# A change to a kernel

A Trainium2 kernel in raw Bass. Each change is traced through the code before it is run; then its result is given, and at the end why.

## The inputs

From the reference program:

~~~python
kernel_name = 'mk_sandwich_d1_jaxref_r4_2019e7'
~~~

The reference program's inputs, by name, type and shape:

~~~text
L0_attn_x: float32 [4, 1024, 512]
L0_attn_w_qkv: float32 [1536, 512]
L0_attn_b_qkv: float32 [1536]
L0_attn_w_out: float32 [512, 512]
L0_attn_b_out: float32 [512]
L0_ffn_router_weight: float32 [8, 512]
L0_ffn_gate_up_proj: float32 [8, 704, 512]
L0_ffn_down_proj: float32 [8, 512, 352]
L0_ffn_sh_gate_w: float32 [1408, 512]
L0_ffn_sh_up_w: float32 [1408, 512]
L0_ffn_sh_down_w: float32 [512, 1408]
L0_ffn_shared_gate_w: float32 [1, 512]
~~~

## The kernel

This version passes the check below. Parts that the changes do not touch are left out, as marked.

~~~python
import itertools
import math
from contextlib import ExitStack
import numpy as np
import concourse.bass as bass
from concourse import mybir
ALU = mybir.AluOpType
ACT = mybir.ActivationFunctionType
F32 = mybir.dt.float32
F32R = mybir.dt.float32r
I32 = mybir.dt.int32
AX = mybir.AxisListType
P = 128
D = 512
KT = D // P
HEADS, HD = 16, 32
GH = P // HD
G = HEADS // GH
TOK = 512
NC = TOK // P
NB = 8
SEQ = 1024
NCH = NB * NC
E, I_MOE, I_SH = 8, 352, 1408
NT = I_SH // P
NF = NB * NT
R = E + 1
EPS = 1e-5
RSQRT_GUESS = float(0x5F3759DF)
UNIT = 768
WGU, WDN = 2, 3
RAW = 3
NW = 16
WAS = 4
WAR = 2 * KT
RWW = KT * R
RWPAD = P - 2 * R
GT = 256
NG = (2 * NB * TOK + E * (GT - 1)) // GT
SUB = GT // P
SHORT = (8, 17, 26, 35)
SUBS = [1 if g in SHORT else SUB for g in range(NG)]
GROUP = [g for g in range(NG) for s in range(SUBS[g])]
PART = [s for g in range(NG) for s in range(SUBS[g])]
FULLS = [sum(n == SUB for n in SUBS[:g]) for g in range(NG + 1)]
NJ = len(GROUP)
NZ = NG // 3
ZROWS = NG * GT // NZ
GU = 2 * I_MOE
DT = 3
DROWS = (P, P, I_MOE - 2 * P)
XG = 8
SPLITS_PER_STEP = 4
FW = 16
LEAD = 8
FINALS_FROM, FINALS_TO = 4, 4
LAST = (NB - 1) * NC
FINAL_GROUPS = [range(q, min(q + 2 * NC, LAST)) for q in range(0, LAST, 2 * NC)] + [range(q, q + 2) for q in range(LAST, NCH, 2)]
FINAL_OF = {q: i for i, group in enumerate(FINAL_GROUPS) for q in group}
DX = D + 2
NY = 4
BEFORE = 7
INTERLEAVED = 62
BETWEEN_BLOCKS = 16
PERIOD, FILL_FROM = 44, 60
F_MOE = BEFORE * NT
PLACES = {
    "xin": (-24, -23.77, -23.55, -23.52,),
    "N1A": (1.77,),
    "N1B": (3,),
    "N1": (3.48, 4, 5.45, 6.45,),
    "T1": (5.2, 6.53, 7.2, 8.2,),
    "wa": (7.18, 7.36, 7.54, 7.72, 10.45, 10.01, 12.45, 13.45, 14.45, 15.45, 16.45, 18.77, 23.15, 23.3, 23.45, 23.2,),
    "QK": (10, 11, 12, 13.15, 14, 15, 16, 16.71,),
    "xr": (24, 24.3, 44.45, 44.67,),
    "Z": (16.22, 18.45, 20.6, 21.3, 25.39, 26.39, 28.54, 28.94, 33.63, 33.94, 36.79, 37.49, 41.99, 43.47, 44.92, 45.69,),
    "KT": (18, 27.12, 35.35, 42.69,),
    "S": (19, 20, 22.82, 23.75, 27.39, 27.94, 30.85, 30.94, 35.49, 36.49, 38.49, 39.49, 43.69, 44.69, 46.69, 47.69,),
    "V": (21.15, 21.85, 23.3, 23.85,),
    "IP": (22.07, 24.69, 29.48, 32.03, 37.88, 40.58, 46.23, 48.78,),
    "ST": (25, 32.53, 41.49, 49.32,),
    "OUT": (29.18, 35.39, 43.94, 50.69,),
    "LO": (36.6, 51,),
    "LN": (37.92, 53.57,),
    "L": (38.45, 53.52,),
    "LX": (39.49, 54.8,),
    "x1o": (39.67, 41.23, 52.1, 54.3,),
    "T2": (41.6, 42.6, 56, 56.74,),
    "xto": (58.7,),
    "R1": (58,),
    "R2": (59.41,),
    "SM1": (59.42,),
    "SM2": (60.46,),
    "SM3": (61.11,),
    "SM4": (62.49,),
    "CM": (62.12,),
    "RK": (64.43,),
    "sc": (59.36,),
    "PG": (66.47,),
    "W": (),
    "ws": (),
}
OPENING = {
    "xin": (0, 0, 0, 0,),
    "wa": (0, 0.1, 0.2, 0.3, 0.4, 0.5, 0.6, 0.7, 11, 12, 13, 14, 17, 18, 19, 20,),
    "W": (3.07, 3.17, 7.17, 8.17, 10.88, 11.32, 13.32, 14.32, 15.32, 16.32, 17.32, 18.17, 23.02, 23.17, 23.32, 23.47,),
    "ws": (3.07, 3.17, 7.17, 8.17, 10.88, 11.32, 13.32, 14.32, 15.32, 16.32, 17.32, 18.17, 23.02, 23.17, 23.32, 23.47,),
    "N1A": (1.77,),
    "N1B": (3,),
    "N1": (2.61, 3.16, 4.61, 5.61,),
    "T1": (4.47, 5.8, 6.47, 6.59,),
    "QK": (10.32, 11.32, 12.32, 13.47, 14.32, 15.32, 16.32, 17.03,),
    "Z": (16.22, 18.45, 20.6, 21.3, 25.39, 26.39, 28.54, 28.94, 34.49, 34.8, 37.65, 38.35, 42.17, 43.65, 45.1, 45.87,),
    "KT": (18, 27.12, 37.13, 42.87,),
    "S": (19, 20, 22, 23.75, 27.39, 27.94, 30.85, 30.94, 36.35, 37.35, 39.35, 40.35, 43.87, 44.87, 46.87, 47.87,),
    "V": (21.15, 21.85, 23.3, 23.85,),
    "IP": (21.6, 24.6, 29.39, 31.94, 39.04, 41.35, 46.32, 48.87,),
    "ST": (25, 32.94, 42.35, 49.87,),
    "OUT": (28.27, 35.39, 44.8, 50.87,),
}
ARGS = {"Z": (NC, G), "S": (NC, G), "IP": (NC, 2)}
def attention_offsets(a):
    s = []
    for kind, places in PLACES.items():
        if a == 0:
            places = OPENING.get(kind, places)
        if a == 0 and kind == "xto":
            continue
        shape = ARGS.get(kind, (len(places),) if len(places) > 1 else ())
        for args, at in zip(itertools.product(*(range(n) for n in shape)), places):
            s.append((at, (kind, a, *args)))
    if a == 0:
        for i in range(NZ):
            s.append((20 + 8 * (i // G) + i % G, ("zf", a, i)))
    return s
def ffn_parts(n):
    first = [("GA", n)]
    second = [("UP", n), ("SI", n)]
    third = []
    f, t = divmod(n, NT)
    if n % F_MOE:
        first.insert(0, ("HH", n - 1))
        first.insert(1, ("HL", n - 1))
    if n + 1 < NF:
        first.insert(0, ("SPL", n + 1, 0))
        second.insert(0, ("SPL", n + 1, 1))
        for half in range(2):
            u = 2 * (n + 1) + half + RAW
            if u < 2 * NF:
                (first, second)[half].insert(1, ("raw", u))
    if n % F_MOE:
        third += ffn_down(n - 1)
    if t == 0 and n != F_MOE:
        if f:
            first.insert(0, ("xti", f))
    return [first, second, third]
def ffn_last(n):
    return [("HH", n), ("HL", n)] + ffn_down(n)
def ffn_down(n):
    f, t = divmod(n, NT)
    out = [("DN", n)]
    if t == NT - 1:
        for c in range(NC):
            out += [("EV", f, c), ("sho", f, c)]
    return out
def split_plan():
    queue = [(kind, g, n) for g in range(1, NG) for kind, count in (("WG", KT), ("WD", DT)) for n in range(count)]
# ... lines 168 to 182 left out
    def split():
        if splits:
            kind, g, n = splits.pop(0)
            out.append((kind, g, n))
            if kind == "WG" and n == KT - 1 and g + 2 < NG:
                out.append(("rgu", g + 2))
            if kind == "WD" and n == DT - 1 and g + 1 < NG:
                out.append(("rdn", g + 1))
# ... lines 191 to 209 left out
SPLIT_PLAN = split_plan()
def final_chunk(q):
    return [("FX", q), ("fo", q)]
PASSES = {"T1": 2, "QK": 12, "V": 12, "KT": 2, "S": 4, "IP": 6, "ST": 4, "OUT": 12, "T2": 2, "R1": 12, "R2": 2, "RK": 1,
          "GA": 12, "UP": 12, "DN": 12}
def passes(pieces):
    return sum(PASSES.get(p[0], 0) for p in pieces)
def schedule():
# ... lines 218 to 261 left out
    cut = ends.index(("EV", BEFORE - 1, 2))
    start, tail = moe_step(0), moe_step(NJ)
# ... lines 264 to 266 left out
    after = [part for n in range(F_MOE, NF) for part in ffn_parts(n)]
    seq += tail[:1] + after[0] + tail[1:]
    after[0] = []
    queue = []
# ... lines 271 to 279 left out
    for i, part in enumerate(after):
        seq += [p for p in part if p[0] not in ("EV", "sho")]
        upto = max(0, (i - FINALS_FROM + 1) * len(queue) // (len(after) - FINALS_FROM - FINALS_TO))
        for p in queue[given:upto]:
            seq += p
        given = max(given, upto)
    for p in ffn_last(NF - 1):
        if p[0] not in ("EV", "sho"):
            seq += [p]
    for i, group in enumerate(FINAL_GROUPS):
        if group[0] >= LAST:
            seq += [("FA", q) for q in group] + [("FR", i)]
    for q in range(LAST, NCH):
        seq += [("FX", q), ("FY", q), ("fz", q)]
    return seq
PIECES = schedule()
PARTS = {"N1A": "V", "N1B": "V", "N1": "A", "W": "AV", "T1": "PAV", "QK": "PA", "V": "PV", "KT": "PV", "Z": "A", "S": "PV",
         "IP": "PAV", "ST": "PV", "OUT": "PV", "LO": "V", "LN": "A", "L": "V", "LX": "A", "T2": "PAV", "R1": "PA", "R2": "PV",
         "SM1": "AV", "SM2": "V", "SM3": "V", "SM4": "V", "CM": "V", "RK": "PV", "PG": "V", "SP": "V",
         "SPL": "AV", "GA": "P", "UP": "P", "SI": "AV", "HH": "A", "HL": "V", "DN": "P", "EV": "A",
         "WG": "AV", "WD": "AV", "GU": "P", "HT": "PAV", "XT": "PAV", "MS": "AV", "MD": "PA",
         "FA": "V", "FR": "V", "FX": "A", "FY": "V",
         "zf": "G", "xin": "S", "xr": "S", "ws": "S", "x1o": "G", "xto": "G", "sc": "G", "sho": "G", "xg": "G", "rgu": "G", "rdn": "G",
         "wa": "S", "raw": "S", "xti": "S", "yo": "G", "fl": "S", "fx": "S", "fz": "S", "fo": "G"}
ORDER = {e: [p for p in PIECES if e in PARTS[p[0]]] for e in "PAVSG"}
PLACE = {e: {p: i + 1 for i, p in enumerate(ORDER[e])} for e in "PAV"}
BANKED = [p for p in ORDER["P"] if p[0] in
          ("T1", "QK", "V", "KT", "S", "IP", "ST", "OUT", "T2", "R1", "R2", "RK")]
ALONE = sum(p in BANKED for p in ORDER["P"][:ORDER["P"].index(("GA", 0))])
BANK = {p: i % 8 if i < ALONE else 6 + i % 2 for i, p in enumerate(BANKED)}
def bank_before(piece):
    i = BANKED.index(piece)
    return next((p for p in reversed(BANKED[:i]) if BANK[p] == BANK[piece]), None)
def last_alone(bank):
    return next(p for p in reversed(BANKED[:ALONE]) if BANK[p] == bank)
def done(engine, *piece):
    return PLACE[engine][piece]
R_THR = 0
R_LE = R_THR + 16
R_GIDX = R_LE + E * E
R_PCOL = R_GIDX + NG
R_CODE = R_PCOL + 1
R_TRI = R_CODE + NG
R_SUM = R_TRI + P
R_W = R_SUM + R
def build(nc, x, w_att, w_ffn, w_gu, w_dn, w_router, b_qk, b_v, b_out, t_mask, t_dq, t_dk, t_lam, t_blk, t_ident,
# ... lines 326 to 328 left out
    xt_d = nc.dram_tensor("xt_scratch", [NB, 2, P, KT * TOK], F32, kind="Internal").ap()
    acc_d = nc.dram_tensor("ffn_out", [NB * TOK + GT, D], F32, kind="Internal").ap()
    ws_d = nc.dram_tensor("att_w_split", [NW, 2, P, D], F32, kind="Internal").ap()
    xs_d = nc.dram_tensor("x1_normed_by_expert", [NG * GT, DX], F32, kind="Internal").ap()
    wgu_d = w_gu.rearrange("e p n -> (e p) n")
    wdn_d = w_dn.rearrange("e p n -> (e p) n")
    with ExitStack() as ctx:
        def sb(name, shape, dt=F32, scope=ctx):
            return scope.enter_context(nc.sbuf_tensor(name, [P] + shape, dt))
        def sem(name):
            return ctx.enter_context(nc.semaphore(name))
# ... lines 340 to 346 left out
        ids = sb("token_id", [NCH + SUB], I32)
# ... lines 348 to 360 left out
        def ffn_small(scope, tag):
            hid = sb("hidden" + tag, [TOK], scope=scope)
            return (hid, hid, sb("hidden_hi" + tag, [TOK], F32R, scope=scope),
                    sb("hidden_lo" + tag, [TOK], F32R, scope=scope))
        phase1 = ExitStack()
# ... lines 366 to 377 left out
        wa_lo = sb("att_w_lo", [WAS, D], F32R, scope=phase1)
        xin = sb("x_in", [NC, D], scope=phase1)
        nst = sb("x_stats", [NC, 6], scope=phase1)
        nmv = sb("x_mean_var", [NC, 2], scope=phase1)
        nvs = sb("x_var_scaled", [4, NC], scope=phase1)
        nrstd, nrtmp = sb("x_rstd", [NC], scope=phase1), sb("x_rstd_tmp", [NC], scope=phase1)
        nshift = sb("x_shift", [NC], scope=phase1)
        pst, pmv = sb("pair_stats", [2, 6], scope=phase1), sb("pair_mean_var", [2, 2], scope=phase1)
        pvs, prtmp = sb("pair_var_scaled", [4, 2], scope=phase1), sb("pair_rstd_tmp", [2], scope=phase1)
        orstd, oshift = sb("projected_rstd", [2], scope=phase1), sb("projected_shift", [2], scope=phase1)
        lrstd, lshift = sb("x1_rstd", [2], scope=phase1), sb("x1_shift", [2], scope=phase1)
        xn2 = sb("x1_normed", [NC, DX], scope=phase1)
        xa_hi = sb("x_normedT_hi", [KT, TOK], F32R, scope=phase1)
        xa_lo = sb("x_normedT_lo", [KT, TOK], F32R, scope=phase1)
        xs_hi = sb("xT_staged_hi", [KT, TOK], F32R, scope=phase1)
        xs_lo = sb("xT_staged_lo", [KT, TOK], F32R, scope=phase1)
        qT = sb("qT", [G, TOK], scope=phase1)
        kT = sb("kT", [G, TOK], scope=phase1)
        v = sb("v", [NC, D], scope=phase1)
        qz = sb("q_one_head", [2, GH, P], scope=phase1)
        qd = sb("q_decayed", [G, P], scope=phase1)
        kd = sb("k_decayed", [D], scope=phase1)
# ... lines 400 to 412 left out
        before = sb("chosen_before", [NC + 1, E], scope=phase1)
        posE = sb("pos_by_expert", [NC, E], scope=phase1)
        posT = sb("pos_masked", [2, NC, E], scope=phase1)
        cnt, pages, new, cum, page_end, page_base, away, fresh, had, had_end = (sb(n, [E], scope=phase1) for n in (
            "count", "pages", "pages_new", "pages_cum", "page_end", "page_base", "page_away", "page_fresh", "pages_had",
            "pages_had_end"))
        total = sb("pages_total", [1], scope=phase1)
        owner, owner_new, later = (sb(n, [NG], scope=phase1) for n in ("page_owner", "page_owner_new", "page_later"))
        above = sb("count_above", [E, 16], scope=phase1)
        upto_new = sb("pages_new_upto", [E, E], scope=phase1)
        past = sb("page_past", [NG, E], scope=phase1)
        rw_raw = xn2[:, 1, 0:RWW].rearrange("p (k r) -> p k r", r=R)
        unused_row = [xn2[:, 2 + i, :] for i in range(SUB)]
        raw_flat = raw[:, :, :].rearrange("p r u -> p (r u)")
        def wa_raw(u):
            i = u % WAR
            if i < KT:
                return raw_flat[:, i * D:(i + 1) * D]
            return (shs if i < KT + 2 else o)[:, i % 2, :]
        phase1.close()
        phase2 = ExitStack()
        sgm = sb("moe_silu", [2, I_MOE], scope=phase2)
# ... lines 435 to 437 left out
        y = sb("moe_y", [NY, D], scope=phase2)
        xg = sb("moe_x", [XG, DX], scope=phase2)
        mx_hi = sb("moe_xT_hi", [2, KT, P], F32R, scope=phase2)
        mx_lo = sb("moe_xT_lo", [2, KT, P], F32R, scope=phase2)
        rgu = sb("moe_gu_raw", [2, KT * GU], scope=phase2)
        rdn = sb("moe_dn_raw", [DT * D], scope=phase2)
        gu_hi = sb("moe_gu_hi", [2, KT, GU], F32R, scope=phase2)
        gu_lo = sb("moe_gu_lo", [2, KT, GU], F32R, scope=phase2)
# ... lines 446 to 454 left out
        fvs = sb("fin_var_scaled", [4, NCH], scope=phase3)
        frstd, frtmp = sb("fin_rstd", [NCH], scope=phase3), sb("fin_rstd_tmp", [NCH], scope=phase3)
        fshift = sb("fin_shift", [NCH], scope=phase3)
        phase3.close()
        ps = ctx.enter_context(nc.psum_tensor("banks", [P, 8, D], F32))
# ... lines 460 to 463 left out
        mxt, mht = ps[:, 6, :], ps[:, 7, 0:DT * P]
        const_in, late_in = sem("const_in"), sem("late_const_in")
        const_v, const_a, const_p = sem("const_v"), sem("const_a"), sem("const_p")
        p_piece, a_piece, v_piece = sem("pe_piece"), sem("act_piece"), sem("dve_piece")
        v_step = sem("dve_step")
        x_in = [sem(f"x_in{i}") for i in range(NC)]
        xr_in = [sem(f"x_residual_in{i}") for i in range(2)]
        wr_in = [sem(f"att_w_raw_in{i}") for i in range(WAR)]
        ws_out = [sem(f"att_w_split_out{i}") for i in range(WAS)]
        wa_in = [sem(f"att_w_in{i}") for i in range(WAS)]
        x1_out = [sem(f"x1_out{i}") for i in range(2)]
        xt_out = sem("xT_out")
        xt_in = [sem(f"xT_in{k}") for k in range(KT)]
        xt_used = sem("xT_used")
        xs_zero, acc_zero, unused_id = sem("x1_by_expert_zero"), sem("ffn_out_zero"), sem("unused_row_id")
        second_weight = sem("second_weight")
        xs_out = [sem(f"x1_by_expert_out{i}") for i in range(NC)]
        sh_out = [sem(f"shared_out{i}") for i in range(2)]
        raw_in = [sem(f"raw_in{i}") for i in range(RAW)]
        xg_in = [sem(f"moe_x_in{i}") for i in range(XG)]
        rgu_in = [sem(f"moe_gu_in{i}") for i in range(2)]
        rdn_in = sem("moe_dn_in")
        y_out = [sem(f"moe_y_added{i}") for i in range(SUB)]
        fin_in = [sem(f"fin_in{i}") for i in range(FW)]
        fx1_in = [sem(f"fin_x1_in{c}") for c in range(NC)]
        last_down, last_stored = sem("last_down"), sem("last_stored")
        out_stored = [sem(f"out_stored{i}") for i in range(FW)]
        N_CONST, N_LATE = 3, 11
        def small(n):
            return small1 if n < F_MOE else small3
        def added(j):
            return y_out[PART[j]], 16 * ((FULLS if PART[j] else range(NG))[GROUP[j]] + 1)
        def pool_piece(pool, kind, *args):
            if kind == "zf":
                a, i = args
                pool.wait_ge(p_piece, done("P", "S", a, *divmod(i, G)))
                if i == 0:
                    pool.wait_ge(const_p, SUB)
                    pool.wait_ge(unused_id, SUB)
                    tail = acc_d[(NB - 1) * TOK:, :].rearrange("(n p) d -> p n d", p=P)
                    pool.dma_start(out=tail, in_=unused_row[0][:, 0:D].unsqueeze(1).to_broadcast([P, NC + SUB, D])).then_inc(acc_zero, 16)
                rows = xs_d[i * ZROWS:(i + 1) * ZROWS, :].rearrange("(n s p) d -> s p n d", p=P, s=SUB)
                for k in range(SUB):
                    pool.dma_start(out=rows[k], in_=unused_row[k].unsqueeze(1).to_broadcast([P, ZROWS // GT, DX])
                                   ).then_inc(xs_zero, 16)
            elif kind == "x1o":
                a, c = args
                pool.wait_ge(v_piece, done("V", "L", a, c // 2))
                pool.dma_start(out=out_d[NC * a + c], in_=x1[:, c % 2, :]).then_inc(x1_out[c % 2], 16)
            elif kind == "xto":
                a, = args
                pool.wait_ge(v_piece, done("V", "T2", a, NC - 1))
                pool.dma_start(out=xt_d[a, 0], in_=xs_hi[:, :, :].rearrange("p k t -> p (k t)").bitcast(F32)).then_inc(xt_out, 16)
                pool.dma_start(out=xt_d[a, 1], in_=xs_lo[:, :, :].rearrange("p k t -> p (k t)").bitcast(F32)).then_inc(xt_out, 16)
            elif kind == "sc":
                a, = args
                pool.wait_ge(v_piece, max(done("V", "RK", a), done("V", "SM4", a)))
                if a == 0:
                    pool.wait_ge(xs_zero, 16 * SUB * NZ)
                for k in range(2):
                    for c in range(NC):
                        pool.indirect_dma_start(
                            out=xs_d[:, :], out_offset=bass.IndirectOffsetOnAxis(ap=posi[:, NC * a + c, k:k + 1], axis=0),
                            in_=xn2[:, c, :], in_offset=None).then_inc(xs_out[c], 16)
                    if k == 0:
                        for c in range(NC):
                            pool.wait_ge(xs_out[c], 32 * a + 16)
                        pool.tensor_copy(xn2[:, :, D], cw2[:, :]).then_inc(second_weight, 1)
                        pool.wait_ge(second_weight, a + 1)
            elif kind == "sho":
                f, c = args
                pool.wait_ge(a_piece, done("A", "EV", f, c))
                pool.dma_start(out=acc_d[(NC * f + c) * P:(NC * f + c + 1) * P, :], in_=shs[:, c % 2, :]).then_inc(sh_out[c % 2], 16)
            elif kind == "xg":
                j, = args
                if j >= XG:
                    pool.wait_ge(*added(j - XG))
                pool.indirect_dma_start(
                    out=xg[:, j % XG, :], out_offset=None, in_=xs_d[:, :],
                    in_offset=bass.IndirectOffsetOnAxis(ap=xidx[:, GROUP[j], PART[j]:PART[j] + 1], axis=0)).then_inc(xg_in[j % XG], 16)
            elif kind == "rgu":
                g, = args
                if g == 0:
                    pool.wait_ge(a_piece, done("A", "SM1", NB - 1))
                    pool.wait_ge(xt_out, 32 * (NB - 1))
                    for c in range(NC):
                        pool.wait_ge(xs_out[c], 32 * NB)
                    for i in range(2):
                        pool.wait_ge(x1_out[i], 16 * NCH // 2)
                    pool.wait_ge(v_piece, done("V", "SP", 5))
                if g >= 2:
# ... lines 555 to 565 left out
            elif kind == "yo":
# ... lines 567 to 572 left out
                if j == 0:
                    pool.wait_ge(acc_zero, 16)
                    for i in range(2):
                        pool.wait_ge(sh_out[i], 16 * BEFORE * NC // 2)
# ... lines 577 to 585 left out
        def last_use(a, u):
            if u < 0:
                a, u = a - 1, u + NW
            return ("QK", a, u) if u < 8 else ("V" if u < 12 else "OUT", a, NC - 1)
        def w_landed(a, u):
            return 32 * ((a - 1) * (NW // WAS) + u // WAS + 1)
        def sp_piece(sp, kind, *args):
            if kind == "xin":
                a, c = args
                if a:
                    sp.wait_ge(p_piece, done("P", "T1", a - 1, c))
                sp.dma_start(out=xin[:, c, :], in_=x_d[a, c]).then_inc(x_in[c], 16)
            elif kind == "xr":
                a, c = args
                n = a * (NC // 2) + c // 2
                if n:
                    sp.wait_ge(x1_out[c % 2], 16 * n)
                    sp.wait_ge(a_piece, done("A", "LX", *divmod(n - 1, 2)))
                sp.dma_start(out=x1[:, c % 2, :], in_=x_d[a, c]).then_inc(xr_in[c % 2], 16)
            elif kind == "wa":
# ... lines 606 to 629 left out
            elif kind == "xti":
                f, = args
                sp.wait_ge(xt_out, 32 * f)
                for k in range(KT):
# ... lines 634 to 637 left out
                    for i, dst in ((0, xt_hi), (1, xt_lo)):
                        sp.dma_start(out=dst[:, k, :].bitcast(F32),
                                     in_=xt_d[f, i][:, k * TOK:(k + 1) * TOK]).then_inc(xt_in[k], 16)
            elif kind == "fl":
                q, = args
# ... lines 643 to 649 left out
            elif kind == "fx":
                c, = args
                if c == 0:
                    for i in range(2):
                        sp.wait_ge(x1_out[i], 16 * NCH // 2)
                sp.dma_start(out=fx1[:, c, :], in_=out_d[LAST + c]).then_inc(fx1_in[c], 16)
            elif kind == "fz":
# ... lines 657 to 659 left out
        def fin_in_count(q):
            return 16 * (q // FW + 1)
        def three(pe, out_ap, l_hi, l_lo, r_hi, r_lo, start, stop):
            pe.matmul(out_ap, l_hi, r_hi, start=start, stop=False)
            pe.matmul(out_ap, l_hi, r_lo, start=False, stop=False)
            return pe.matmul(out_ap, l_lo, r_hi, start=False, stop=stop)
        def bank_of(piece):
            return ps[:, BANK[piece], :]
        def pe_evicted(pe, old):
            if "A" in PARTS[old[0]]:
                pe.wait_ge(a_piece, done("A", *old))
            if "V" in PARTS[old[0]]:
                pe.wait_ge(v_piece, done("V", *old))
        def pe_bank(pe, piece):
            old = bank_before(piece)
            if old:
                pe_evicted(pe, old)
            return bank_of(piece)
        def x1T(a):
            return (xs_hi, xs_lo) if a else (xt_hi, xt_lo)
        def pe_attention(pe, piece):
            kind, a, *args = piece
            b = pe_bank(pe, piece)
            if kind in ("T1", "T2"):
                c, = args
                pe.wait_ge(a_piece, done("A", "N1", a, c) if kind == "T1" else done("A", "LX", a, c // 2))
                normed = xn2[:, c, 0:D] if kind == "T2" else xin[:, c, :]
                for k in range(KT):
# ... lines 688 to 742 left out
            elif kind == "OUT":
                c, = args
                if c == 0:
# ... lines 746 to 748 left out
                    else:
                        pe.wait_ge(v_piece, done("V", "W", a, 15))
                pe.wait_ge(v_piece, done("V", "IP", a, c, 1))
                for k in range(KT):
                    mm = three(pe, b, oT_hi[:, k, :], oT_lo[:, k, :], wa_hi[:, k, :], wa_lo[:, k, :],
                               k == 0, k == KT - 1)
            elif kind == "R1":
                pe.wait_ge(v_piece, done("V", "T2", a, NC - 1))
                for k in range(KT):
                    both = rw[:, k * 2 * R:k * 2 * R + P]
                    pe.matmul(b, both, x1T(a)[0][:, k, :], start=k == 0, stop=False)
                    mm = pe.matmul(b, both, x1T(a)[1][:, k, :], start=False, stop=k == KT - 1)
            elif kind == "R2":
                pe.wait_ge(a_piece, done("A", "R1", a))
                for c in range(NC):
                    mm = pe.matmul(b[:, c * R:(c + 1) * R], lgT[0:2 * R, c * P:(c + 1) * P],
                                   route[0:2 * R, R_SUM:R_SUM + R],
                                   start=True, stop=True)
            elif kind == "RK":
                pe.wait_ge(v_piece, done("V", "CM", a))
                pe.matmul(b[:, 0:(NC + 1) * E], ones[:, :], before[:, :, :].rearrange("p c e -> p (c e)"),
                          start=True, stop=False)
# ... lines 771 to 773 left out
        def pe_ffn(pe, kind, n):
            f, t = divmod(n, NT)
            if kind in ("GA", "UP"):
# ... lines 777 to 788 left out
                for k in range(KT):
# ... lines 790 to 792 left out
                    elif kind == "GA" and t == 0 and k == 0:
                        pe.wait_ge(v_piece, done("V", "T2", 0, NC - 1))
                    mm = three(pe, dst, wgu_hi[:, n % WGU, ks], wgu_lo[:, n % WGU, ks],
                               xt_hi[:, k, :], xt_lo[:, k, :], k == 0, k == KT - 1)
# ... lines 797 to 858 left out
        def chunked(b):
            return b.rearrange("p (k t) -> p k t", t=P)
        def act_attention(act, piece):
            kind, a, *args = piece
            if "P" in PARTS[kind]:
                b = bank_of(piece)
                act.wait_ge(p_piece, done("P", *piece))
            if kind in ("T1", "T2"):
                c, = args
                if a > (kind == "T2") and c == 0:
                    act.wait_ge(p_piece, done("P", *(("V", a - 1, NC - 1) if kind == "T1" else ("R1", a - 1))))
                    if kind == "T2":
                        act.wait_ge(xt_out, 32 * (a - 1))
                op = act.copy((xa_hi if kind == "T1" else x1T(a)[0])[:, :, c * P:(c + 1) * P], chunked(b))
            elif kind == "N1":
                c, = args
                act.wait_ge(v_piece, done("V", "N1B", a))
                op = act.activation(xin[:, c, :], xin[:, c, :], ACT.Identity, bias=nshift[:, c:c + 1],
                                    scale=nrstd[:, c:c + 1])
            elif kind == "LN":
                h, = args
                act.wait_ge(v_piece, done("V", "LO", a, h))
                for i in range(2):
                    op = act.activation(o[:, i, :], o[:, i, :], ACT.Identity, bias=oshift[:, i:i + 1],
                                        scale=orstd[:, i:i + 1])
            elif kind == "LX":
                h, = args
                act.wait_ge(v_piece, done("V", "L", a, h))
                if (a, h) == (0, 1):
                    act.wait_ge(acc_zero, 16)
                    act.wait_ge(xs_zero, 16 * SUB * NZ)
                for i in range(2):
                    if a:
                        act.wait_ge(xs_out[2 * h + i], 32 * a)
                    op = act.activation(xn2[:, 2 * h + i, 0:D], x1[:, i, :], ACT.Identity, bias=lshift[:, i:i + 1],
                                        scale=lrstd[:, i:i + 1])
            elif kind == "W":
                u, = args
                act.wait_ge(wr_in[u % WAR], 16 * (u // WAR + 1))
                if u >= WAS:
# ... lines 899 to 917 left out
            elif kind == "IP":
                c, half = args
                if half == 0 and c > 0:
                    act.wait_ge(p_piece, done("P", "OUT", a, c - 1))
                elif half == 0 and a:
                    act.wait_ge(p_piece, done("P", "OUT", a - 1, NC - 1))
                op = act.copy(oT_hi[:, 2 * half:2 * half + 2, :], chunked(b[:, 0:2 * P]))
            elif kind == "R1":
                op = act.copy(lgT[0:2 * R, :], b[0:2 * R, :])
            elif kind == "SM1":
                act.wait_ge(v_piece, done("V", "SM1", a))
                act.activation(sm["z"][:, :, :], lg[:, :, E:R], ACT.Exp, scale=-1.0)
                op = act.activation(sm["e"][:, :, :], sm["d"][:, :, :], ACT.Exp)
# ... lines 931 to 957 left out
        def act_evict(act, f, c):
            q = NC * f + c
            act.wait_ge(p_piece, done("P", "DN", f * NT + NT - 1))
            if q >= 2:
                act.wait_ge(sh_out[c % 2], 16 * (q // 2))
            act.wait_ge(v_piece, done("V", "SM4", f))
            act.activation(shs[:, c % 2, :], acc[:, c, :], ACT.Copy, scale=sig[:, q:q + 1]).then_inc(a_piece, 1)
        def act_moe(act, kind, i, *args):
# ... lines 966 to 998 left out
        def act_final(act, q):
            act.wait_ge(v_piece, done("V", "FR", FINAL_OF[q]))
            act.activation(fsh[:, q, :], fsh[:, q, :], ACT.Identity, bias=fshift[:, q:q + 1],
                           scale=frstd[:, q:q + 1]).then_inc(a_piece, 1)
        steps = [0]
        def chain(ve, op):
            steps[0] += 1
            op.then_inc(v_step, 1)
            ve.wait_ge(v_step, steps[0])
# ... lines 1008 to 1021 left out
        def normalisers(ve, mean_var, n, vs, y_, t, shift):
            rsqrt(ve, mean_var[:, :, 1], n, vs, y_, t)
            return ve.scalar_tensor_tensor(out=shift, in0=mean_var[:, :, 0], scalar=-1.0, in1=y_, op0=ALU.mult,
                                           op1=ALU.mult)
        def pair_stats(ve, src):
            for i in range(2):
                op = ve.bn_stats(pst[:, i, :], src[:, i, :])
            chain(ve, op)
            for i in range(2):
                op = ve.bn_aggr(pmv[:, i, :], pst[:, i, :])
            chain(ve, op)
        def wide(t):
            return t.to_broadcast([P, NC, E])
        def first_of_largest(ve, src, largest, onehot):
            chain(ve, ve.tensor_reduce(sm[largest][:, :, :], sm[src][:, :, :], AX.X, ALU.max))
            chain(ve, ve.tensor_tensor(sm["oh"][:, :, :], sm[src][:, :, :], wide(sm[largest][:, :, :]), ALU.is_equal))
            chain(ve, ve.tensor_tensor(sm["key"][:, :, :], sm["oh"][:, :, :],
                                       rank[:, :].unsqueeze(1).to_broadcast([P, NC, E]), ALU.mult))
            chain(ve, ve.tensor_reduce(sm["km"][:, :, :], sm["key"][:, :, :], AX.X, ALU.max))
            return ve.tensor_tensor(onehot, sm["key"][:, :, :], wide(sm["km"][:, :, :]), ALU.is_equal)
        def dve_short_pages(ve, stage):
# ... lines 1043 to 1050 left out
            def over(t):
                return t.unsqueeze(1).to_broadcast([P, NG, NG])
            def down(t):
                return t.unsqueeze(2).to_broadcast([P, NG, NG])
            if stage == 0:
                ve.wait_ge(v_piece, done("V", "PG", NB - 1))
                ve.tensor_scalar(page, gidx, 1.0 / GT, None, ALU.mult)
                ve.tensor_scalar(last_page[:, :], had_end[:, :], -float(GT), None, ALU.add)
# ... lines 1059 to 1097 left out
        def dve_attention(ve, piece):
# ... lines 1099 to 1107 left out
            elif kind == "N1B":
                ve.wait_ge(v_piece, done("V", "N1A", a))
                for c in range(NC):
                    op = ve.bn_aggr(nmv[:, c, :], nst[:, c, :])
# ... lines 1112 to 1126 left out
            elif kind == "V":
                if a:
                    ve.wait_ge(p_piece, done("P", "ST", a - 1, args[0]))
                op = ve.tensor_tensor(v[:, args[0], :], b, bv[:, :], ALU.add)
            elif kind == "KT":
# ... lines 1132 to 1155 left out
            elif kind == "LO":
                h, = args
                ve.wait_ge(v_piece, done("V", "OUT", a, 2 * h + 1))
                pair_stats(ve, o)
                op = normalisers(ve, pmv, 2, pvs[:, :, :], orstd[:, :], prtmp[:, :], oshift[:, :])
            elif kind == "L":
                h, = args
                n = 2 * a + h
                ve.wait_ge(a_piece, done("A", "LN", a, h))
                for i in range(2):
                    ve.wait_ge(xr_in[i], 16 * (n + 1))
# ... lines 1167 to 1169 left out
                if n:
                    ve.wait_ge(a_piece, done("A", "LX", *divmod(n - 1, 2)))
                op = normalisers(ve, pmv, 2, pvs[:, :, :], lrstd[:, :], prtmp[:, :], lshift[:, :])
            elif kind == "R2":
                op = ve.tensor_copy(lg[:, :, :], b[:, 0:NC * R].rearrange("p (c r) -> p c r", r=R))
            elif kind == "SM1":
                ve.wait_ge(v_piece, done("V", "R2", a))
                l8 = lg[:, :, 0:E]
                chain(ve, ve.tensor_reduce(sm["max"][:, :, :], l8, AX.X, ALU.max))
                op = ve.tensor_tensor(sm["d"][:, :, :], l8, wide(sm["max"][:, :, :]), ALU.subtract)
            elif kind == "SM2":
                ve.wait_ge(a_piece, done("A", "SM1", a))
                chain(ve, ve.tensor_reduce(sm["sum"][:, :, :], sm["e"][:, :, :], AX.X, ALU.add))
                chain(ve, ve.reciprocal(sm["rcp"][:, :, :], sm["sum"][:, :, :]))
                chain(ve, ve.tensor_tensor(sm["p"][:, :, :], sm["e"][:, :, :], wide(sm["rcp"][:, :, :]), ALU.mult))
                op = first_of_largest(ve, "p", "m1", oh[0][:, :, :])
            elif kind == "SM3":
                ve.wait_ge(v_piece, done("V", "SM2", a))
                chain(ve, ve.scalar_tensor_tensor(out=sm["d"][:, :, :], in0=oh[0][:, :, :], scalar=-4.0,
                                                  in1=sm["p"][:, :, :], op0=ALU.mult, op1=ALU.add))
                op = first_of_largest(ve, "d", "m2", oh[1][:, :, :])
            elif kind == "SM4":
                ve.wait_ge(v_piece, done("V", "SM3", a))
                chain(ve, ve.tensor_tensor(sm["s"][:, :, :], sm["m1"][:, :, :], sm["m2"][:, :, :], ALU.add))
                chain(ve, ve.reciprocal(sm["rs"][:, :, :], sm["s"][:, :, :]))
# ... lines 1195 to 1199 left out
            elif kind == "CM":
                ve.wait_ge(v_piece, done("V", "SM3", a))
                ve.tensor_tensor(chosen[:, :, :], oh[0][:, :, :], oh[1][:, :, :], ALU.add)
                if a:
# ... lines 1204 to 1240 left out
            elif kind == "PG":
                gidx = route[:, R_GIDX:R_GIDX + NG]
                pcol = route[:, R_PCOL:R_PCOL + 1]
                ve.wait_ge(v_piece, done("V", "RK", a))
                ve.tensor_scalar(later[:, :], gidx, total[:, 0:1], None, ALU.is_ge)
                ve.tensor_tensor(past[:, :, :], gidx.unsqueeze(2).to_broadcast([P, NG, E]),
# ... lines 1247 to 1300 left out
        def dve_final(ve, kind, i):
# ... lines 1302 to 1312 left out
            elif kind == "FR":
# ... lines 1314 to 1318 left out
                chain(ve, op)
                rsqrt(ve, fmv[:, own, 1], len(group), fvs[:, :, own], frstd[:, own], frtmp[:, own])
                op = ve.scalar_tensor_tensor(out=fshift[:, own], in0=fmv[:, own, 0], scalar=-1.0, in1=frstd[:, own],
                                             op0=ALU.mult, op1=ALU.mult)
# ... lines 1323 to 1328 left out
        ATT = ("N1A", "N1B", "N1", "W", "T1", "QK", "V", "KT", "Z", "S", "IP", "ST", "OUT", "LO", "LN", "L", "LX", "T2", "R1", "R2",
               "SM1", "SM2", "SM3", "SM4", "CM", "RK", "PG")
        FFN = ("SPL", "GA", "UP", "SI", "HH", "HL", "DN")
        MOE = ("WG", "WD", "GU", "HT", "XT", "MS", "MD")
        @block.sync
        def _(sp):
            for p in ORDER["S"]:
                sp_piece(sp, *p)
            for i in range(FW):
                sp.wait_ge(out_stored[i], 16 * len(range(i, LAST, FW)))
            sp.wait_ge(last_stored, 16 * NC)
        @block.gpsimd
        def _(pool):
            for i in range(SUB):
                pool.memset(unused_row[i], 0.0).then_inc(const_p, 1)
            pool.wait_ge(wr_in[WAR - 1], 16)
            pool.dma_start(out=xn2[:, 1, 0:RWW + RWPAD], in_=w_router).then_inc(late_in, 16)
            pool.dma_start(out=bv[:, :], in_=b_v.partition_broadcast(P)).then_inc(late_in, 16)
            pool.dma_start(out=bo[:, :], in_=b_out.partition_broadcast(P)).then_inc(late_in, 16)
            for dst, src in ((mask, t_mask), (dq, t_dq), (dk, t_dk), (lam, t_lam), (blk, t_blk), (rank, t_rank),
                             (route, t_route), (ids, t_ids)):
                pool.dma_start(out=dst[tuple([slice(None)] * len(dst.shape))], in_=src).then_inc(late_in, 16)
            for p in ORDER["G"]:
                pool_piece(pool, *p)
        @block.tensor
        def _(pe):
            pe.wait_ge(const_in, 16 * N_CONST)
            for p in ORDER["P"]:
                if p == ("R1", 0):
                    pe.wait_ge(const_v, 8)
                    pe.wait_ge(const_a, 1)
                if p[0] in ATT:
                    pe_attention(pe, p)
                elif p[0] in FFN:
                    pe_ffn(pe, *p)
                else:
                    pe_moe(pe, *p)
        @block.scalar
        def _(act):
            for dst, src in ((newton, t_newton), (ident, t_ident), (bqk, b_qk)):
                act.dma_start(out=dst[:, :], in_=src).then_inc(const_in, 16)
            act.wait_ge(const_v, 7)
            act.activation(qT[:, 0, 0:1], ones[:, 0:1], ACT.Identity, bias=ones[:, 0:1], scale=ones[:, 0:1])
            for p in ORDER["A"]:
                if p == ("QK", 0, 0):
                    act.wait_ge(const_in, 16 * N_CONST)
                elif p == ("LN", 0, 0):
                    act.wait_ge(late_in, 16 * N_LATE)
                    act.copy(rw[:, KT * 2 * R:], xn2[:, 1, RWW:RWW + RWPAD])
                    act.copy(rw_halves[:, :, 0, :], rw_raw).then_inc(const_a, 1)
                if p[0] in ATT:
                    act_attention(act, p)
                elif p[0] in FFN:
                    act_ffn(act, *p)
                elif p[0] in MOE:
                    act_moe(act, *p)
                elif p[0] == "EV":
                    act_evict(act, *p[1:])
                else:
                    act_final(act, *p[1:])
        @block.vector
        def _(ve):
            ve.memset(qz[:, :, :, :], 0.0).then_inc(const_v, 1)
            ve.memset(state[:, :, :], 0.0).then_inc(const_v, 1)
            ve.memset(ones[:, :], 1.0).then_inc(const_v, 1)
            for t in (had, had_end, total, owner):
                ve.memset(t[:, :], 0.0).then_inc(const_v, 1)
            late = next(p for p in ORDER["V"] if p[0] in ("V", "KT"))
            for p in ORDER["V"]:
                if p == ("N1B", 0):
                    ve.wait_ge(const_in, 16 * N_CONST)
                elif p == late:
                    ve.wait_ge(late_in, 16 * N_LATE)
                    ve.wait_ge(const_p, SUB)
                    for i in range(SUB):
                        ve.tensor_copy(unused_row[i][:, D + 1:DX].bitcast(I32), ids[:, NCH + i:NCH + i + 1]).then_inc(unused_id, 1)
                elif p == ("L", 0, 0):
                    ve.wait_ge(const_a, 1)
                    ve.tensor_tensor(rw_halves[:, :, 1, :], rw_raw, rw_halves[:, :, 0, :].bitcast(F32), ALU.subtract).then_inc(const_v, 1)
                if p[0] == "SP":
                    dve_short_pages(ve, p[1])
                elif p[0] in ATT:
                    dve_attention(ve, p)
                elif p[0] in FFN:
                    dve_ffn(ve, *p)
                elif p[0] in MOE:
                    dve_moe(ve, *p)
                else:
                    dve_final(ve, *p)
def decay_tables():
# ... lines 1419 to 1429 left out
    return {
# ... lines 1431 to 1436 left out
        "rank": np.tile(np.arange(E, 0, -1, dtype=f), (P, 1)),
        "newton": np.tile(np.array([64, -64, -16, -4], f), (P, 1)),
# ... lines 1439 to 1453 left out
def kernel(L0_attn_x, L0_attn_w_qkv, L0_attn_b_qkv, L0_attn_w_out, L0_attn_b_out, L0_ffn_router_weight,
# ... lines 1455 to 1458 left out
    A = np.asarray
# ... lines 1460 to 1463 left out
    def stationary(w):
        return w.reshape(NT, P, KT, P).transpose(0, 3, 2, 1).reshape(NT, P, D)
# ... lines 1466 to 1486 left out
    args = {n: nc.dram_tensor(n, list(a.shape), mybir.dt.from_np(a.dtype), kind="ExternalInput").ap()
            for n, a in arrays.items()}
    out = nc.dram_tensor("out", [NB * TOK, D], F32, kind="ExternalOutput").ap()
# ... lines 1490 to 1493 left out
~~~

## The check

Each version is built for the chip and then run in the instruction-level simulator with its race detector on. The run must end, and the outputs must be finite and agree with the reference within bounds. A version can fail by a data race, a semaphore race, a deadlock, NaN or inf, wrong values, a read of memory that it has not written, or a refusal by the build. The simulator fills memory that was never written with NaN and refuses most reads of bytes that still belong to an earlier tile.

## Change 1, to the kernel above

~~~diff
--- before.py
+++ after.py
@@ -44,12 +44,13 @@
 PART = [s for g in range(NG) for s in range(SUBS[g])]
 FULLS = [sum(n == SUB for n in SUBS[:g]) for g in range(NG + 1)]
 NJ = len(GROUP)
-NZ = NG // 3
-ZROWS = NG * GT // NZ
+PAGES = [min(NG, ((a + 1) * 2 * TOK + E * (GT - 1)) // GT) for a in range(NB)]
+FILLS = [range(q, min(q + 3, PAGES[0])) for q in range(0, PAGES[0], 3)]
 GU = 2 * I_MOE
 DT = 3
 DROWS = (P, P, I_MOE - 2 * P)
 XG = 8
+FILL_AT = 28
 SPLITS_PER_STEP = 4
 FW = 16
 LEAD = 8
@@ -130,8 +131,11 @@
         for args, at in zip(itertools.product(*(range(n) for n in shape)), places):
             s.append((at, (kind, a, *args)))
     if a == 0:
-        for i in range(NZ):
-            s.append((20 + 8 * (i // G) + i % G, ("zf", a, i)))
+        for i in range(len(FILLS)):
+            s.append((20 + 4 * i, ("zf", a, i)))
+    else:
+        for i in range(PAGES[a] - PAGES[a - 1]):
+            s.append((FILL_AT + 4 * i, ("zl", a, i)))
     return s
 def ffn_parts(n):
     first = [("GA", n)]
@@ -299,7 +303,7 @@
          "SPL": "AV", "GA": "P", "UP": "P", "SI": "AV", "HH": "A", "HL": "V", "DN": "P", "EV": "A",
          "WG": "AV", "WD": "AV", "GU": "P", "HT": "PAV", "XT": "PAV", "MS": "AV", "MD": "PA",
          "FA": "V", "FR": "V", "FX": "A", "FY": "V",
-         "zf": "G", "xin": "S", "xr": "S", "ws": "S", "x1o": "G", "xto": "G", "sc": "G", "sho": "G", "xg": "G", "rgu": "G", "rdn": "G",
+         "zf": "G", "zl": "G", "xin": "S", "xr": "S", "ws": "S", "x1o": "G", "xto": "G", "sc": "G", "sho": "G", "xg": "G", "rgu": "G", "rdn": "G",
          "wa": "S", "raw": "S", "xti": "S", "yo": "G", "fl": "S", "fx": "S", "fz": "S", "fo": "G"}
 ORDER = {e: [p for p in PIECES if e in PARTS[p[0]]] for e in "PAVSG"}
 PLACE = {e: {p: i + 1 for i, p in enumerate(ORDER[e])} for e in "PAV"}
@@ -387,6 +391,7 @@
         orstd, oshift = sb("projected_rstd", [2], scope=phase1), sb("projected_shift", [2], scope=phase1)
         lrstd, lshift = sb("x1_rstd", [2], scope=phase1), sb("x1_shift", [2], scope=phase1)
         xn2 = sb("x1_normed", [NC, DX], scope=phase1)
+        unused_row = sb("unused_row", [DX], scope=phase1)
         xa_hi = sb("x_normedT_hi", [KT, TOK], F32R, scope=phase1)
         xa_lo = sb("x_normedT_lo", [KT, TOK], F32R, scope=phase1)
         xs_hi = sb("xT_staged_hi", [KT, TOK], F32R, scope=phase1)
@@ -422,7 +427,6 @@
         upto_new = sb("pages_new_upto", [E, E], scope=phase1)
         past = sb("page_past", [NG, E], scope=phase1)
         rw_raw = xn2[:, 1, 0:RWW].rearrange("p (k r) -> p k r", r=R)
-        unused_row = [xn2[:, 2 + i, :] for i in range(SUB)]
         raw_flat = raw[:, :, :].rearrange("p r u -> p (r u)")
         def wa_raw(u):
             i = u % WAR
@@ -475,7 +479,7 @@
         xt_out = sem("xT_out")
         xt_in = [sem(f"xT_in{k}") for k in range(KT)]
         xt_used = sem("xT_used")
-        xs_zero, acc_zero, unused_id = sem("x1_by_expert_zero"), sem("ffn_out_zero"), sem("unused_row_id")
+        xs_filled, xs_filled_later, acc_zero, unused_id = sem("x1_by_expert_filled"), sem("x1_by_expert_filled_later"), sem("ffn_out_zero"), sem("unused_row_id")
         second_weight = sem("second_weight")
         xs_out = [sem(f"x1_by_expert_out{i}") for i in range(NC)]
         sh_out = [sem(f"shared_out{i}") for i in range(2)]
@@ -493,19 +497,22 @@
             return small1 if n < F_MOE else small3
         def added(j):
             return y_out[PART[j]], 16 * ((FULLS if PART[j] else range(NG))[GROUP[j]] + 1)
+        def fill_pages(pool, first, count, signal):
+            rows = xs_d[first * GT:(first + count) * GT, :].rearrange("(n p) d -> p n d", p=P)
+            pool.dma_start(out=rows, in_=unused_row[:, :].unsqueeze(1).to_broadcast([P, count * SUB, DX])).then_inc(signal, 16)
         def pool_piece(pool, kind, *args):
             if kind == "zf":
                 a, i = args
                 pool.wait_ge(p_piece, done("P", "S", a, *divmod(i, G)))
                 if i == 0:
-                    pool.wait_ge(const_p, SUB)
-                    pool.wait_ge(unused_id, SUB)
+                    pool.wait_ge(const_p, 1)
+                    pool.wait_ge(unused_id, 1)
                     tail = acc_d[(NB - 1) * TOK:, :].rearrange("(n p) d -> p n d", p=P)
-                    pool.dma_start(out=tail, in_=unused_row[0][:, 0:D].unsqueeze(1).to_broadcast([P, NC + SUB, D])).then_inc(acc_zero, 16)
-                rows = xs_d[i * ZROWS:(i + 1) * ZROWS, :].rearrange("(n s p) d -> s p n d", p=P, s=SUB)
-                for k in range(SUB):
-                    pool.dma_start(out=rows[k], in_=unused_row[k].unsqueeze(1).to_broadcast([P, ZROWS // GT, DX])
-                                   ).then_inc(xs_zero, 16)
+                    pool.dma_start(out=tail, in_=unused_row[:, 0:D].unsqueeze(1).to_broadcast([P, NC + SUB, D])).then_inc(acc_zero, 16)
+                fill_pages(pool, FILLS[i][0], len(FILLS[i]), xs_filled)
+            elif kind == "zl":
+                a, i = args
+                fill_pages(pool, PAGES[a - 1] + i, 1, xs_filled_later)
             elif kind == "x1o":
                 a, c = args
                 pool.wait_ge(v_piece, done("V", "L", a, c // 2))
@@ -519,7 +526,9 @@
                 a, = args
                 pool.wait_ge(v_piece, max(done("V", "RK", a), done("V", "SM4", a)))
                 if a == 0:
-                    pool.wait_ge(xs_zero, 16 * SUB * NZ)
+                    pool.wait_ge(xs_filled, 16 * len(FILLS))
+                else:
+                    pool.wait_ge(xs_filled_later, 16 * (PAGES[a] - PAGES[0]))
                 for k in range(2):
                     for c in range(NC):
                         pool.indirect_dma_start(
@@ -884,9 +893,6 @@
             elif kind == "LX":
                 h, = args
                 act.wait_ge(v_piece, done("V", "L", a, h))
-                if (a, h) == (0, 1):
-                    act.wait_ge(acc_zero, 16)
-                    act.wait_ge(xs_zero, 16 * SUB * NZ)
                 for i in range(2):
                     if a:
                         act.wait_ge(xs_out[2 * h + i], 32 * a)
@@ -1339,8 +1345,7 @@
             sp.wait_ge(last_stored, 16 * NC)
         @block.gpsimd
         def _(pool):
-            for i in range(SUB):
-                pool.memset(unused_row[i], 0.0).then_inc(const_p, 1)
+            pool.memset(unused_row[:, :], 0.0).then_inc(const_p, 1)
             pool.wait_ge(wr_in[WAR - 1], 16)
             pool.dma_start(out=xn2[:, 1, 0:RWW + RWPAD], in_=w_router).then_inc(late_in, 16)
             pool.dma_start(out=bv[:, :], in_=b_v.partition_broadcast(P)).then_inc(late_in, 16)
@@ -1399,9 +1404,8 @@
                     ve.wait_ge(const_in, 16 * N_CONST)
                 elif p == late:
                     ve.wait_ge(late_in, 16 * N_LATE)
-                    ve.wait_ge(const_p, SUB)
-                    for i in range(SUB):
-                        ve.tensor_copy(unused_row[i][:, D + 1:DX].bitcast(I32), ids[:, NCH + i:NCH + i + 1]).then_inc(unused_id, 1)
+                    ve.wait_ge(const_p, 1)
+                    ve.tensor_copy(unused_row[:, D + 1:DX].bitcast(I32), ids[:, NCH:NCH + 1]).then_inc(unused_id, 1)
                 elif p == ("L", 0, 0):
                     ve.wait_ge(const_a, 1)
                     ve.tensor_tensor(rw_halves[:, :, 1, :], rw_raw, rw_halves[:, :, 0, :].bitcast(F32), ALU.subtract).then_inc(const_v, 1)
~~~

### Trace

1. The hunks in order.
 - Constants: `NZ`, `ZROWS` give way to `PAGES`, `FILLS`, `FILL_AT`.
 - Schedule: fewer `zf` pieces, new `zl` pieces for a ≥ 1, with a `PARTS` entry on Pool.
 - SBUF: a new `unused_row` [P, 514] in `phase1`. The two aliases `xn2[:, 2 + i, :]` go.
 - Semaphores: `xs_zero` becomes `xs_filled` and `xs_filled_later`.
 - `fill_pages`, `zf`, `zl`: writes of `xs_d` and of the tail of `acc_d` now come from the single row.
 - `sc`: waits changed. ACT `LX`: two waits removed.
 - Pool memset: one instead of two. DVE copy of the id: one instead of two, from `ids[:, NCH]` only.

2. The arithmetic. NG = (8192 + 2040)//256 = 39. PAGES[0] = 3064//256 = 11, PAGES[1] = 4088//256 = 15, then 19, 23, 27, 31, 35, and 10232//256 = 39. FILLS are 0–2, 3–5, 6–8, 9–10: four fills. Each later block adds four pages, and 11 + 28 = 39, so every page is filled once.

3. Can block a scatter past PAGES[a]? After block a there are 1024(a+1) choices over 8 experts. Rounding up to pages adds at most 255 rows per expert, so the number of pages opened is at most PAGES[a]. The unprinted part of `RK` picks the pages; the names `pages_new` and `total` suggest consecutive numbering, but those lines are partly left out.

4. The fill waits. `zf` i runs 0..3 and waits for `S` (0,0)..(0,3), all real pieces. `sc` 0 waits `xs_filled` 64, which four DMAs of 16 meet exactly. `sc` 1 waits 16·4 = 64 on `xs_filled_later`, `sc` 4 waits 256, `sc` 7 waits 448. Each is the full sum of the `zl` pieces up to that block, provided none of block a+1 is issued earlier.

5. Could `zl` of block a+1 precede `sc` of block a and fill the count? `sc` sits at 59.36. With `PERIOD` 44 the next block's first `zl` would be at 44 + 28 = 72. The placing code in `schedule` is left out. On this spacing the order is right, and `zl` itself has no wait that could block. No cycle shows.

6. Does a `zl` write race with the scatter of the block before? `zl` (a, i) fills page PAGES[a-1] + i, while `sc` a-1 stays below PAGES[a-1]. The bytes are disjoint if the detector goes by actual indices. The old code already keeps four unordered scatters into `xs_d[:, :]` in flight, which a whole-tensor rule would not allow. That question closes.

7. Who writes `unused_row` before the first read? Pool memsets it with `const_p` +1; DVE waits `const_p` 1 and writes column 513, `unused_id` +1; `zf` 0 waits for both. Later `zf` and `zl` are behind those waits on the same sequencer. The operands are one int32 element in SBUF and a broadcast DMA source, both legal. The destination "(n p) d -> p n d" for three pages is [128, 6, 514], matching the broadcast.

8. The removed `LX` waits protected `xn2[:, 2:4]`, which the fills no longer read. That use is gone, so `LX` (0,1) is free. But `unused_row` lies in `phase1`, and `phase2` is allocated over those bytes. What orders the last readers before a phase 2 write? The `zl` and `zf` fills are waited for in `sc`, and `rgu` 0 waits `xs_out` at 32·NB, so they close.

9. The tail DMA also reads `unused_row`, and it signals only `acc_zero`. Formerly `LX` waited for it early. The only printed wait left is in `yo` at j == 0. `rgu`, `xg` and the MoE work start before a `yo` can. `rgu` 0 waits for `SM1`, `xt_out`, `xs_out`, `x1_out` and `SP` 5, not `acc_zero`. The DMA page of the Trainium skill says a later descriptor's completion on one queue of an engine means earlier ones have finished reading. A later fill's full `xs_filled` would then cover these reads on the chip, if they share engines and queue. By semaphores alone nothing covers them. Which phase 2 buffer lies there cannot be formed: part of both scopes is left out. This is a possible race, not a certain one.

10. The merging of the two ids. Formerly the rows of part 0 carried `ids[:, NCH]` and those of part 1 `ids[:, NCH + 1]`. Now both halves of a page carry `ids[:, NCH]`. The extent `NB * TOK + GT` of `acc_d` gives 256 spare rows, one per row of a page, and now unused rows p and 128 + p would name the same spare row.

11. Does anything add into those rows at the same time? `yo` adds the expert output into `acc_d` and signals `y_out[PART[j]]`, one semaphore per part, with a separate count for each. If every add waited for the one before, a single semaphore would do. Two semaphores fit the two adds of a page being in flight together, which is safe when a page's tokens are all different. The deciding `yo` lines are partly left out.

12. Run it: a page holding 100 tokens. Part 0 has unused rows 100..127 and part 1 has 0..127 unused. Both adds target spare rows 100..127. The DMA page says an accumulate beside another access of the same bytes needs a wait on the earlier one's semaphore. The addends come from zero rows with zero weight, and spare rows are not in the output, so values survive. The overlap remains as two unordered accesses to the same DRAM rows. Pages filled only in part are certain, since 8 experts seldom have counts that are multiples of 256.

13. Other endings. Shifted `xs_d` coverage leaves no unfilled page before a gather: `sc` 7 waits for all 28 later fills and `rgu` 0 waits for its scatters. Trash values stay finite. Growth is 2056 bytes per partition, and the total cannot be formed.

14. Weighing. Page coverage, fill counts and the initialisation of the row all close. Two places stay open, both unordered accesses: the spare rows of `acc_d`, now shared by both parts of a page, and the tail's read of `unused_row` under a phase 2 write. The shared spare rows come first in likelihood, since the two `y_out` semaphores point at concurrent adds. The forecast is a data race in DRAM, with a pass remaining possible if the unprinted `yo` lines serialise the two parts.

Verdict before the run: it fails with a data race (chance of passing: 36 in 100).

### Result

The version failed with a data race.

~~~text
RaceCondition: Single-core race (core 0)
READ(ffn_out) without proper synchronization with prior op WRITE(ffn_out) that updates moe_y_added0 to 592, but this READ only waited on moe_y_added0 >= 576. Both are SDMA packets (numbered per (queue, engine) ring, over the whole run, in the order their producers registered them): prior is packet #401 on SWDGE queue 0 (qPoolDynamic) engine 7; current is packet #403 on SWDGE queue 0 (qPoolDynamic) engine 7: same ring (engine 7), but no packet from #401 up to (not including) #403 carries DMB, and a bit on the later packet itself orders nothing before it. Remedy: DMB on the earlier packet (or on [cut]
Prior Instruction I-2606 :  PL DMACopy out=[dt.float32@ffn_out_set:[[512, 4352], [1, 512]]] in=[dt.float32@moe_y_set:[[2048, 128], [1, 512]], dt.int32@moe_x_set+2569:[[4112, 128], [1, 1]], R[Pool_last_index_2604]] queue=qPoolDynamic mode=Copy oob_is_err=True cce_op=AluOpType.add single_packet=False ant_dge_precooked=False  update:S[moe_y_added0]+=16
Current Instruction I-2616 :  PL DMACopy out=[dt.float32@ffn_out_set:[[512, 4352], [1, 512]]] in=[dt.float32@moe_y_set+512:[[2048, 128], [1, 512]], dt.int32@moe_x_set+3083:[[4112, 128], [1, 1]], R[Pool_last_index_2614]] queue=qPoolDynamic mode=Copy oob_is_err=True cce_op=AluOpType.add single_packet=False ant_dge_precooked=False  update:S[moe_y_added1]+=16
~~~

## Trying a fix

Steps 10 to 12 found this. The adds I-2606 (`moe_y_added0`, 592) and I-2616 (`moe_y_added1`, waited 576) now share spare rows of `ffn_out`, because both page halves carry `ids[:, NCH]`. The repair restores `ids[:, NCH + 1]` to part 1. The message is cut in its remedy.

~~~diff
--- before.py
+++ after.py
@@ -392,5 +392,5 @@
         lrstd, lshift = sb("x1_rstd", [2], scope=phase1), sb("x1_shift", [2], scope=phase1)
         xn2 = sb("x1_normed", [NC, DX], scope=phase1)
-        unused_row = sb("unused_row", [DX], scope=phase1)
+        unused_row = sb("unused_row", [DX + 2], scope=phase1)
         xa_hi = sb("x_normedT_hi", [KT, TOK], F32R, scope=phase1)
         xa_lo = sb("x_normedT_lo", [KT, TOK], F32R, scope=phase1)
@@ -499,6 +499,8 @@
             return y_out[PART[j]], 16 * ((FULLS if PART[j] else range(NG))[GROUP[j]] + 1)
         def fill_pages(pool, first, count, signal):
-            rows = xs_d[first * GT:(first + count) * GT, :].rearrange("(n p) d -> p n d", p=P)
-            pool.dma_start(out=rows, in_=unused_row[:, :].unsqueeze(1).to_broadcast([P, count * SUB, DX])).then_inc(signal, 16)
+            rows = xs_d[first * GT:(first + count) * GT, :].rearrange("(n s p) d -> s p n d", p=P, s=SUB)
+            pool.dma_start(out=rows[0], in_=unused_row[:, 0:DX].unsqueeze(1).to_broadcast([P, count, DX])).then_inc(signal, 16)
+            pool.dma_start(out=rows[1, :, :, 0:D], in_=unused_row[:, 0:D].unsqueeze(1).to_broadcast([P, count, D])).then_inc(signal, 16)
+            pool.dma_start(out=rows[1, :, :, D:DX], in_=unused_row[:, DX:DX + 2].unsqueeze(1).to_broadcast([P, count, 2])).then_inc(signal, 16)
         def pool_piece(pool, kind, *args):
             if kind == "zf":
@@ -507,5 +509,5 @@
                 if i == 0:
                     pool.wait_ge(const_p, 1)
-                    pool.wait_ge(unused_id, 1)
+                    pool.wait_ge(unused_id, SUB)
                     tail = acc_d[(NB - 1) * TOK:, :].rearrange("(n p) d -> p n d", p=P)
                     pool.dma_start(out=tail, in_=unused_row[:, 0:D].unsqueeze(1).to_broadcast([P, NC + SUB, D])).then_inc(acc_zero, 16)
@@ -527,7 +529,7 @@
                 pool.wait_ge(v_piece, max(done("V", "RK", a), done("V", "SM4", a)))
                 if a == 0:
-                    pool.wait_ge(xs_filled, 16 * len(FILLS))
+                    pool.wait_ge(xs_filled, 48 * len(FILLS))
                 else:
-                    pool.wait_ge(xs_filled_later, 16 * (PAGES[a] - PAGES[0]))
+                    pool.wait_ge(xs_filled_later, 48 * (PAGES[a] - PAGES[0]))
                 for k in range(2):
                     for c in range(NC):
@@ -1406,5 +1408,6 @@
                     ve.wait_ge(late_in, 16 * N_LATE)
                     ve.wait_ge(const_p, 1)
-                    ve.tensor_copy(unused_row[:, D + 1:DX].bitcast(I32), ids[:, NCH:NCH + 1]).then_inc(unused_id, 1)
+                    for i in range(SUB):
+                        ve.tensor_copy(unused_row[:, D + 1 + 2 * i:D + 2 + 2 * i].bitcast(I32), ids[:, NCH + i:NCH + i + 1]).then_inc(unused_id, 1)
                 elif p == ("L", 0, 0):
                     ve.wait_ge(const_a, 1)
~~~

The halves of a page again name different spare rows, as in the passing kernel. Each fill now has three DMAs over disjoint bytes, hence 48 per fill: 192 for block 0, up to 1344 later. The row grows by only 8 bytes, against 2056 for a second full row, so space should hold. The risks are the 8-byte runs being refused and the tail's read of `unused_row`, which no semaphore covers before phase 2. Both look smaller than the fault removed. Chance of passing: 84 in 100.

The patched version passed the check.

The run confirms that distinct ids for the two parts remove the race, and that the 48-per-fill waits and the two extra columns are accepted; the patched version was not run on a chip. The patch cures the fault and adds no order between the adds. It gives up the single DMA per fill: 96 fill DMAs against 32. The count of 576 in the message is a wait on `moe_y_added0`, not on `moe_y_added1`. The words "no semaphore covers before phase 2" are too strong. The tail and the fills both go out from Pool over 128 partitions, so in each ring that holds reads of the tail the packets of later fills follow them. Within one ring a later packet's write comes after an earlier packet's read, so the full count of `xs_filled`, for which `sc` 0 waits, covers those reads too. That the first phase 2 write into these bytes comes after that wait rests on left-out lines.

## Why change 1 failed

The deciding rule is in the DMA page of the Trainium skill: an accumulate needs a wait on an earlier access of the same bytes, and sharing a ring is no substitute. Before the change the two adds of one page needed no such wait between them, since `ids[:, NCH + i]` gave each part its own spare rows. A chip can lose one such addition; the addends are likely zero and the rows likely outside the output, but the `ids` contents and `yo` lines are left out.

The trace in hindsight. The forecast was right, by the right cause. Steps 10 and 12 hold and decided it. Step 11 rested on left-out `yo` lines and inferred concurrent adds from the two `y_out` semaphores; the message bears that out. Step 12's page of 100 tokens is an example only: a group in `SHORT` has no part 1. Its word "certain" is too strong: counts that are seldom multiples of 256 make partly filled pages likely, not certain. Steps 3 and 5 also leaned on left-out lines. Step 9 was too cautious in counting the tail's read of `unused_row` as a possible race. `acc_zero` is awaited only in `yo` among the printed lines, but the later fills in the same rings cover that read once `sc` 0 has their full count. Only the order of the first phase 2 write after that wait rests on left-out lines.

To carry over. When filler rows for scatter-adds are merged into one source, check that the destination indices they carry still differ between any two accumulating DMAs that no semaphore wait orders.
